# A change to a kernel

A Trainium2 kernel in raw Bass. Each change is traced through the code before it is run; then its result is given, and at the end why.

## The inputs

From the reference program:

~~~python
kernel_name = 'mk_gnn_preln_d2_gnn_r8_570a43'
~~~

The reference program's inputs, by name, type and shape:

~~~text
x: float32 [6250, 160]
src: int32 [100000]
dst: int32 [100000]
edge_attr_16: float32 [100000, 16]
edge_attr_4: float32 [100000, 4]
node_vec1: float32 [6250, 1]
L0_gnn_wm000: float32 [64, 1, 64]
L0_gnn_wm011: float32 [64, 1, 32]
L0_gnn_wm101: float32 [32, 1, 32]
L0_gnn_wm110: float32 [32, 1, 64]
L0_gnn_lm0: float32 [64, 64]
L0_gnn_lm1: float32 [32, 32]
L0_gnn_wu000: float32 [64, 64, 64]
L0_gnn_wu011: float32 [64, 32, 32]
L0_gnn_wu101: float32 [32, 64, 32]
L0_gnn_wu110: float32 [32, 32, 64]
L0_gnn_lu0: float32 [64, 64]
L0_gnn_lu1: float32 [32, 32]
L1_gnn_W_ss: float32 [64, 64]
L1_gnn_W_sv: float32 [64, 32]
L1_gnn_W_vs: float32 [32, 32]
L1_gnn_W_vv: float32 [32, 64]
L1_gnn_W_rad: float32 [160, 16]
L1_gnn_b_rad: float32 [160]
L1_gnn_L_s: float32 [64, 64]
L1_gnn_L_v: float32 [32, 32]
~~~

## The kernel

This version passes the check below. Parts that the changes do not touch are left out, as marked.

~~~python
from contextlib import ExitStack
import concourse.bass as bass
from concourse import mybir
import numpy as np
P = 128
N, E = 6250, 100000
F, S, V = 160, 64, 32
NB = -(-N // P)
NBE = NB + NB % 2
NN = NB * P
EC = -(-E // P)
EN = EC * P
SW = 2 * P
W = (EN + NB * (SW - 1)) // SW
W = -(-W // 20) * 20
Q = -(-W // P)
R0, R1 = 8, 32
# ... lines 18 to 22 left out
A0 = F + 6 * V + F
RH = 3 * V + F
XU = 3 * V + A0
TM = S + 3 * V + 3 * V
TW = TM + 3 * V
# ... lines 28 to 33 stand in the diff
HG = -(-NB // 4)
assert KC * P == A0
WB = 0
# ... lines 37 to 39 left out
WG = WF + 2 * F
W110 = WG + GZ
WC = W110 + 8 * S
WS = WC + V
C_ID, C_TRI, C_ONE, C_IOTA, C_WIN = 0, P, 2 * P, 3 * P, 4 * P
C_PAIR = 4 * P + Q
CW = C_PAIR + S
EPS = 1e-5
def program(nc, xin, rec0, rec1, key0, key1, wsmall, wscale, wbig, const, out):
    f32, i32 = mybir.dt.float32, mybir.dt.int32
    ALU, ACT, AX = mybir.AluOpType, mybir.ActivationFunctionType, mybir.AxisListType
    ds = bass.ds
    ctx = ExitStack()
    with ctx:
        ctx.enter_context(nc.allow_non_contiguous_dma(reason="short tables"))
        def sb(name, shape, dt=f32):
            return ctx.enter_context(nc.sbuf_tensor(name, shape, dt))
        def sem(name):
            return ctx.enter_context(nc.semaphore(name))
        hD = nc.dram_tensor("h_rows", [NN, RH], f32).ap()
# ... lines 60 to 67 stand in the diff
        hS = sb("hS", [P, NB, F])
        RW = (TSLOTS * XU + 2 * P) * 4
        room = sb("room", [P, RW])
        ws = sb("ws", [P, WS])
        cst = sb("cst", [P, CW])
        base = sb("base", [P, W])
        rw0 = sb("rw0", [P, PSLOTS, 4, R0], i32)
        rwz = sb("rwz", [P, 2, 4, RZ])
# ... lines 76 to 82 stand in the diff
        def early(words):
            at[0] += words
            return acc[:, at[0] - words:at[0]]
        keys, blki, blkf, rank, posi = (early(EC) for _ in range(5))
        eq = [early(EC) for _ in range(2)]
# ... lines 88 to 108 stand in the diff
        x0_t, x0_t_sb, c_mm, c_sb = sem("x0_t"), sem("x0_t_sb"), sem("c_mm"), sem("c_sb")
        dv = sem("dv")
        dv_cnt = [sem(f"dv_cnt{l}") for l in range(2)]
        dv_rank = [sem(f"dv_rank{l}") for l in range(2)]
        dv_bn = sem("dv_bn")
        piece = [[sem(f"piece{l}{h}") for h in range(2)] for l in range(2)]
# ... lines 115 to 127 stand in the diff
        wbig_in, u_x_in = sem("wbig_in"), sem("u_x_in")
        agg_c, agg_t, agg_t_sb, agg_mm, agg_sb = sem("agg_c"), sem("agg_t"), sem("agg_t_sb"), sem("agg_mm"), sem("agg_sb")
# ... lines 130 to 142 left out
        xu = room[:, 0:TSLOTS * 4 * XU].rearrange("p (s c f) -> p s c f", s=TSLOTS, c=4)
# ... lines 144 to 180 left out
        sc = late(2 * 4 * F).rearrange("p (s c f) -> p s c f", s=2, c=4)
        mg = late(2 * 4 * F).rearrange("p (s c f) -> p s c f", s=2, c=4)
        gt = late(2 * 4 * F).rearrange("p (s c f) -> p s c f", s=2, c=4)
        mq = late(2 * 4 * 6 * V).rearrange("p (s c f) -> p s c f", s=2, c=4)
        azt = late(2 * 2 * P).rearrange("p (s f) -> p s f", s=2)
        rw1 = late(PSLOTS * 4 * R1).bitcast(i32).rearrange("p (s c r) -> p s c r", s=PSLOTS, c=4)
        def loop(eng, n0, n1):
            return eng.Fori(n0, n1)
# ... lines 189 to 200 left out
        def pair_turns(eng, one):
            for s in range(PSLOTS):
                one(0, s)
            with loop(eng, 1, PTURNS - 1) as it:
                for s in range(PSLOTS):
                    one(it, s)
            for s in range(PSLOTS):
                one(PTURNS - 1, s)
        def at_least(eng, sem, value):
            if not isinstance(value, int) or value > 0:
                eng.wait_ge(sem, value)
# ... lines 212 to 219 left out
        block = ctx.enter_context(nc.Block())
        def store_positions(sp, l, part):
# ... lines 222 to 227 stand in the diff
                if not first:
                    sp.wait_ge(sent[0][h], j * (16 * CH))
                sp.dma_start(spos[:, h, :], posD[0][:, ds(k * CH, CH)]).then_inc(piece[0][h], 16)
                sp.dma_start(srec[:, h, 0:CH * R0], rec0[:, ds(k * (CH * R0), CH * R0)]).then_inc(piece[0][h], 16)
            sp.wait_ge(pos_stored, 16 * (part + 1))
            if part == 0:
                for h in range(2):
                    one(0, h, True)
            with loop(sp, *((1, EARLY // 2), (EARLY // 2, PIECES // 2))[part]) as j:
# ... lines 237 to 273 stand in the diff
                sp.dma_start(tD[ds(b * P, P), :], tS).then_inc(u_t_out, 16)
            def one(b, first):
                if not first:
                    sp.wait_ge(y_done, b)
                sp.dma_start(xb, xin[ds(b * P, P), :]).then_inc(u_x_in, 16)
                if not first:
                    rows(b - 1)
                sp.wait_ge(y_done, b + 1)
                sp.dma_start(x2D[ds(b * P, P), :], y).then_inc(u_x2_out, 16)
            one(0, True)
            with loop(sp, 1, NB) as b:
                one(b, False)
            rows(NB - 1)
        @block.sync
# ... lines 288 to 304 stand in the diff
            store_positions(sp, 0, 1)
            store_tables(0)
            send(sp, 1)
            for part in range(2):
# ... lines 309 to 321 stand in the diff
                sp.dma_start(fx[p], x2D[ds(b * P, P), :]).then_inc(f_x_in[p], 16)
# ... lines 323 to 329 stand in the diff
        @block.gpsimd
        def _(pool):
            def scatter(l, load):
                r = (R0, R1)[l]
                def one(j, h):
                    pool.wait_ge(piece[l][h], (j + 1) * 32)
                    pool.sem_inc(pool_go, 1)
                    for k in range(CH):
                        nc.gpsimd.indirect_dma_start(
                            out=eD[l], out_offset=bass.IndirectOffsetOnAxis(ap=spos[:, h, k:k + 1], axis=0),
                            in_=srec[:, h, k * r:(k + 1) * r], in_offset=None).then_inc(sent[l][h], 16)
                if load:
                    def fetch(j, h, first):
# ... lines 343 to 345 left out
                        pool.dma_start(spos[:, h, :], posD[l][:, ds(k * CH, CH)]).then_inc(piece[l][h], 16)
                        pool.dma_start(srec[:, h, 0:CH * r], rec1[:, ds(k * (CH * r), CH * r)]).then_inc(piece[l][h], 16)
# ... lines 348 to 361 left out
                else:
                    with loop(pool, 0, PIECES // 2) as j:
                        for h in range(2):
                            one(j, h)
            def rows_of(table, dst, idx, done):
                nc.gpsimd.indirect_dma_start(out=dst, out_offset=None, in_=table,
# ... lines 368 to 389 stand in the diff
            pair_turns(pool, gather1)
        @block.vector
        def _(dve):
            v = nc.vector
            class Steps:
                def __init__(self, s, start=0):
                    self.s, self.n, self.start = s, 0, start
                def inc(self, ins):
                    self.n += 1
                    ins.then_inc(self.s, 1)
                def link(self, ins):
# ... lines 401 to 415 stand in the diff
                with loop(dve, 0, NBE) as b:
                    dve.wait_ge(dv_cnt[l], b + 1)
                    v.tensor_scalar(eq[0], blkf, iota[:, ds(b, 1)], 0.0, ALU.is_equal, ALU.add,
                                    accum_out=cnt[:, ds(b, 1)]).then_inc(dv_cnt[l], 1)
                dve.wait_ge(dv_cnt[l], NBE + 1)
                c.inc(v.memset(junk[:, 0:1], 0.0))
                dve.wait_ge(dv, c.n)
# ... lines 423 to 432 stand in the diff
                    per = 4 - part
                    v.tensor_scalar(eq[0][:, 0:m], blkf[:, lo:hi], iota[:, 0:1], None, ALU.is_equal).then_inc(dv_rank[l], 1)
                    with loop(dve, 0, NBE // 2) as j:
                        for h in range(2):
# ... lines 437 to 439 left out
                            v.tensor_tensor_scan(run[h][:, 0:m], ones[:, 0:1].to_broadcast((P, m)), eq[h][:, 0:m],
                                                 off[:, ds(b, 1)], ALU.mult, ALU.add).then_inc(dv_rank[l], 1)
# ... lines 442 to 444 left out
                            v.copy_predicated(rank[:, lo:hi], eq[h][:, 0:m].bitcast(i32), run[h][:, 0:m]).then_inc(dv_rank[l], 1)
                            if part == 0:
                                v.tensor_copy(off[:, ds(b, 1)], run[h][:, m - 1:m]).then_inc(dv_rank[l], 1)
                    steps += per * NBE
# ... lines 449 to 471 stand in the diff
            ranks(0)
            dve.wait_ge(in_ws, 32)
            c.link(v.tensor_tensor(ws[:, :], ws[:, :], scl, ALU.mult))
            dve.wait_ge(in_x, 16)
            with loop(dve, 0, NB) as b:
                v.bn_stats(stats[:, ds(b, 1), :].rearrange("p b s -> p (b s)"),
                           xs[:, ds(b, 1), :].rearrange("p b s -> p (b s)")).then_inc(dv_bn, 1)
# ... lines 479 to 486 left out
            v.tensor_tensor(var, var, tmpn, ALU.add).then_inc(var_ready, 1)
            dve.wait_ge(std_ready, 1)
            c.link(v.reciprocal(rstd, tmpn))
            def over(a):
                return a.rearrange("p (b o) -> p b o", o=1).to_broadcast((P, NB, F))
            c.link(v.tensor_tensor(hS[:, :, :], xs, over(mean), ALU.subtract))
            c.link(v.tensor_tensor(hS[:, :, :], hS[:, :, :], over(rstd), ALU.mult))
# ... lines 494 to 501 stand in the diff
            def rows_in(it, s):
                return (it * (PSLOTS // TSLOTS) + s // TSLOTS + 1) * 64
# ... lines 504 to 540 stand in the diff
            def finish(b, k, first=False):
                po = ps[:, 7, 0:F]
                if k == 0:
                    dve.wait_ge(u_x_in, (b + 1) * 16)
                    v.tensor_tensor(xb, xb, hS[:, ds(b, 1), :].rearrange("p b f -> p (b f)"), ALU.add).then_inc(u_fin, 1)
                elif k == 1:
# ... lines 547 to 551 left out
                    v.scalar_tensor_tensor(y[:, S:F].rearrange("p (w k) -> p k w", k=3),
                                           o1s.rearrange("p (k w) -> p k w", k=3), 1.0 / 64,
                                           po[:, S:F].rearrange("p (w k) -> p k w", k=3), ALU.mult, ALU.add).then_inc(u_fin, 1)
                    dve.wait_ge(u_fin, b * U_FIN + 1)
                    v.tensor_tensor(y[:, 0:S], po[:, 0:S], xb[:, 0:S], ALU.add).then_inc(u_fin, 1)
                elif k == 2:
                    dve.wait_ge(u_fin, b * U_FIN + 3)
                    v.tensor_tensor(y[:, S:F], y[:, S:F], xb[:, S:F], ALU.add).then_inc(y_done, 1)
# ... lines 560 to 567 left out
                elif k == 5:
                    dve.wait_ge(u_fin, b * U_FIN + 7)
                    v.tensor_scalar(mv[:, 2:3], mv[:, 1:2], EPS, None, ALU.add).then_inc(u_var, 1)
            def normalised(b, k):
# ... lines 572 to 574 left out
                elif k == 1:
                    dve.wait_ge(u_norm, b * 2 + 1)
                    v.tensor_scalar(hb, y, mv[:, 0:1], mv[:, 3:4], ALU.subtract, ALU.mult).then_inc(u_norm, 1)
# ... lines 578 to 580 left out
            def node(b, p, first=False):
# ... lines 582 to 620 left out
                def behind(part, k):
# ... lines 622 to 664 left out
            dve.wait_ge(tab_in, 96)
# ... lines 666 to 723 stand in the diff
                at_least(dve, f_out[p], i * 16)
                v.tensor_tensor(fo[p], ps[:, 6 + p, 0:F], fx[p], ALU.add).then_inc(f_done, 1)
            def sum_h(b, p):
                at_least(dve, f_t, b - 1)
                v.tensor_tensor(fh[p], acc1[:, ds(b * F, F)], hS[:, ds(b, 1), :].rearrange("p b f -> p (b f)"),
                                ALU.add).then_inc(f_add, 1)
            def next_sum(b, p, i):
                if not (isinstance(b, int) and b == NB - 1):
                    sum_h(b + 1, 1 - p)
            sum_h(0, 0)
            output_pairs(dve, next_sum, total)
        @block.scalar
        def _(act):
            a = nc.scalar
            act.wait_ge(var_ready, 1)
            a.activation(tmpn, var, ACT.Sqrt).then_inc(std_ready, 1)
            act.wait_ge(pos_ready, 1)
            act.dma_start(keys.bitcast(i32), key1).then_inc(in_key[1], 16)
# ... lines 742 to 745 left out
            for g in range(HG):
# ... lines 747 to 751 left out
                a.activation(hC[:, 4 * g:4 * g + n, :].rearrange("p b (w k) -> p b w k", k=3),
                             ps[:, 3 + g % 2, 0:n * V].rearrange("p (b w o) -> p b w o", b=n, o=1).to_broadcast((P, n, V, 3)),
                             ACT.Copy).then_inc(c_sb, 1)
            act.wait_ge(c_sb, HG)
# ... lines 756 to 766 stand in the diff
                                        scale=rw0[:, s, c, 5:6].bitcast(f32))
                last.then_inc(scaled[0], 1)
            act.wait_ge(tab_in, 48)
            pair_turns(act, dist)
            def copy_sums(b, first=False):
# ... lines 772 to 775 left out
                a.activation(ab, acc[:, ds(b * A0, A0)], ACT.Copy).then_inc(agg_c, 1)
# ... lines 777 to 794 left out
            def copy_h2(b):
# ... lines 796 to 798 left out
                a.activation(hS[:, ds(b, 1), :].rearrange("p b f -> p (b f)"), hb, ACT.Copy).then_inc(h2_kept, 1)
# ... lines 800 to 805 left out
            def node(b, p, first=False):
                last = isinstance(b, int) and b == NB - 1
# ... lines 808 to 829 left out
                for j in range(8):
# ... lines 831 to 833 left out
                    if j == 5 and not first:
                        copy_rows(b - 1, isinstance(b, int) and b == 1)
                copy_halves(b, first)
            def copy_halves(b, first=False):
                act.wait_ge(z0_mm, b * 8 + 8)
# ... lines 839 to 845 stand in the diff
            pairs(act, node)
# ... lines 847 to 880 stand in the diff
                act.wait_ge(f_t, b + 1)
                at_least(act, f_mm, b - 1)
# ... lines 883 to 886 left out
        def _(pe):
            t = nc.tensor
            def flip(dst, src):
                return t.matmul(dst, src, ident, start=True, stop=True)
# ... lines 891 to 900 stand in the diff
                at_least(pe, x0_t_sb, g - 1)
                for b in range(4 * g, min(4 * g + 4, NB)):
                    last = flip(ps[0:S, 1 + g % 2, (b - 4 * g) * P:(b - 4 * g + 1) * P], hS[:, b, 0:S])
                last.then_inc(x0_t, 1)
            def c_rows(g):
                pe.wait_ge(x0_t_sb, g + 1)
                at_least(pe, c_sb, g - 1)
                for k in range(min(4, NB - 4 * g)):
                    last = t.matmul(ps[:, 3 + g % 2, k * V:(k + 1) * V], x0T[g % 2][0:S, k * P:(k + 1) * P], ws[0:S, WC:WC + V],
                                    start=True, stop=True)
                last.then_inc(c_mm, 1)
            x0_flips(0)
            for g in range(HG):
# ... lines 914 to 931 stand in the diff
                for k in range(KC):
                    last = turn(ps[:, 5, k * P:k * P + P], ab[:, k * P:k * P + P])
                last.then_inc(agg_t, 1)
            def aggregate(b):
                pe.wait_ge(agg_t_sb, b + 1)
                for k in range(KC):
                    last = t.matmul(ps[:, 5, 0:F], aT[:, k * P:(k + 1) * P], ws[:, WB + k * F:WB + (k + 1) * F],
                                    start=(k == 0), stop=(k == KC - 1))
                last.then_inc(agg_mm, 1)
# ... lines 941 to 958 left out
            def halves(b):
                pe.wait_ge(u0_c, b + 1)
                t.matmul(ps[:, 7, 0:S], u0s, cst[:, C_PAIR:C_PAIR + S], start=False, stop=True).then_inc(u0_mm, 1)
            def node(b, p, first=False):
                last_block = isinstance(b, int) and b == NB - 1
                def g_turned(half):
# ... lines 965 to 967 left out
                    for c in range(4):
                        for k in (0, 2):
                            last = t.matmul(ps[:, 4, c * P:c * P + P], pz[:, k * 512 + c * P:k * 512 + c * P + P], ident,
                                            start=(k == 0), stop=(k == 2))
                    last.then_inc(g_t, 1)
                def z0_turned(j):
# ... lines 974 to 976 left out
                    for c in range(4):
                        last = turn(ps[:, 2 + j % 2, c * P:c * P + P], pz[:, 512 * (j % 3) + c * P:512 * (j % 3) + c * P + P])
                    last.then_inc(z0_t, 1)
                def z0_product(j):
                    pe.wait_ge(z0_t_sb, b * 8 + j + 1)
                    for c in range(4):
                        m = j * 4 + c
                        h = m % 2 * S
                        last = t.matmul(ps[h:h + S, 4, 0:P], w000[:, m * S:(m + 1) * S], cT[j % 2][:, c * P:c * P + P],
# ... lines 986 to 1039 left out
            pe.wait_ge(t_sb, NB - 1)
            h2_flips(NB - 1)
# ... lines 1042 to 1049 stand in the diff
                                        start=(cc == 0), stop=(cc == 1))
                last.then_inc(summed[1], 1)
# ... lines 1052 to 1065 stand in the diff
                    last = t.matmul(ps[:, 2 * t2 + w, 0:GZ], azt[:, t2, w * P:(w + 1) * P], ws[:, WG:WG + GZ], start=True, stop=True)
                last.then_inc(gate_mm, 1)
# ... lines 1068 to 1081 left out
            pe.wait_ge(gate_done, PAIRS)
# ... lines 1083 to 1093 left out
def place(ws, w000, w011, w101, w110, lm0, lm1, m000, m011, m101, m110, lu0, lu1, ss, sv, vs, vv, rad, bias, ls, lv, one_c=None):
# ... lines 1095 to 1133 left out
def kernel(**inputs):
# ... lines 1135 to 1139 left out
    one = lambda shape, value: _np.full(shape, value, _np.float32)
# ... lines 1141 to 1178 left out
~~~

## The check

Each version is built for the chip and then run in the instruction-level simulator with its race detector on. The run must end, and the outputs must be finite and agree with the reference within bounds. A version can fail by a data race, a semaphore race, a deadlock, NaN or inf, wrong values, a read of memory that it has not written, or a refusal by the build. The simulator fills memory that was never written with NaN and refuses most reads of bytes that still belong to an earlier tile.

## Change 1, to the kernel above

~~~diff
--- before.py
+++ after.py
@@ -28,6 +28,11 @@
 PSLOTS, TSLOTS = 10, 5
 PAIRS = W // 2
 PTURNS = PAIRS // PSLOTS
+HALF = PSLOTS // 2
+LEAD = 6
+DUM = 20
+FILLS = W * SW // (P * DUM)
+assert FILLS * P * DUM == W * SW and HALF == TSLOTS
 assert PTURNS * PSLOTS == PAIRS and PSLOTS % TSLOTS == 0 and PSLOTS % 2 == 0
 GZ = 2 * F + 2 * S
 KC = A0 // P
@@ -60,8 +65,8 @@
         tD = nc.dram_tensor("t_rows", [NN, TW], f32).ap()
         x2D = nc.dram_tensor("x2_rows", [NN, F], f32).ap()
         posD = [nc.dram_tensor(f"pos{l}", [P, EC], i32).ap() for l in range(2)]
-        eD = [nc.dram_tensor(f"sorted{l}", [EN + SW, r], i32).ap() for l, r in ((0, R0), (1, R1))]
-        tabD = [nc.dram_tensor(f"windows{l}", [2, Q * P], i32).ap() for l in range(2)]
+        eD = [nc.dram_tensor(f"sorted{l}", [W * SW, r], i32).ap() for l, r in ((0, R0), (1, R1))]
+        tabD = [nc.dram_tensor(f"windows{l}", [1, Q * P], i32).ap() for l in range(2)]
         baseD = [nc.dram_tensor(f"bases{l}", [1, Q * P], f32).ap() for l in range(2)]
         acc = sb("acc", [P, NB * A0])
         acc1 = acc[:, 0:NB * F]
@@ -76,7 +81,7 @@
         srec = sb("srec", [P, 2, CH * R1], i32)
         spos = sb("spos", [P, 2, CH], i32)
         keyp = sb("keyp", [P, TSLOTS, 4])
-        tab = sb("tab", [P, 2 * W], i32)
+        tab = sb("tab", [P, LEAD + W], i32)
         ps = ctx.enter_context(nc.psum_tensor("ps", [P, 8, 512], f32))
         ident, tri, ones, iota = (cst[:, c:c + P] for c in (C_ID, C_TRI, C_ONE, C_IOTA))
         at = [0]
@@ -88,21 +93,21 @@
         run = [early(EC) for _ in range(2)]
         scl = early(WS)
         xs = early(NB * F).rearrange("p (b f) -> p b f", f=F)
-        tail = early(2 * R1).bitcast(i32)
+        dummy = [early(DUM * r).bitcast(i32) for r in (R0, R1)]
         hC = early(NB * 3 * V).rearrange("p (b f) -> p b f", f=3 * V)
         x0T = [early(4 * P) for _ in range(2)]
-        cnt, off, tot, incl, exc, nwin, nwi, wend, pad, mask, junk = (early(NBE) for _ in range(11))
+        cnt, off, tot, exc, nwin, nwi, wend, mask, junk = (early(NBE) for _ in range(9))
         stats = early(NB * 6).rearrange("p (b s) -> p b s", s=6)
         mean, var, tmpn, rstd = (early(NB) for _ in range(4))
-        wb_, wst, wpad, wbase = (early(Q) for _ in range(4))
-        wsti, wbi = (early(Q).bitcast(i32) for _ in range(2))
+        wb_, wbase = (early(Q) for _ in range(2))
+        wbi = early(Q).bitcast(i32)
         assert at[0] <= NB * A0
         in_key = [sem(f"in_key{l}") for l in range(2)]
         in_x, in_c, in_ws = sem("in_x"), sem("in_c"), sem("in_ws")
         cnt_ready, off_ready = sem("cnt_ready"), sem("off_ready")
         pos_ready, pos_stored = sem("pos_ready"), sem("pos_stored")
         tabs_ready, tabs_stored = sem("tabs_ready"), sem("tabs_stored")
-        tail_ready, tail_stored = sem("tail_ready"), sem("tail_stored")
+        dummy_ready, filled = sem("dummy_ready"), [sem(f"filled{l}") for l in range(2)]
         var_ready, std_ready = sem("var_ready"), sem("std_ready")
         h_ready, h_stored = sem("h_ready"), sem("h_stored")
         acc_clear = sem("acc_clear")
@@ -115,13 +120,14 @@
         sent = [[sem(f"sent{l}{h}") for h in range(2)] for l in range(2)]
         tab_in = sem("tab_in")
         pool_go = sem("pool_go")
-        rec_in = [[sem(f"rec_in{l}{s}") for s in range(PSLOTS)] for l in range(2)]
+        rec_in = [[sem(f"rec_in{l}{h}") for h in range(2)] for l in range(2)]
         row_in = [[sem(f"row_in{l}{s}") for s in range(TSLOTS)] for l in range(2)]
         key_done = [sem(f"key_done{l}") for l in range(2)]
         scaled = [sem(f"scaled{l}") for l in range(2)]
         built = [sem(f"built{l}") for l in range(2)]
         summed = [sem(f"summed{l}") for l in range(2)]
         added = [sem(f"added{l}") for l in range(2)]
+        added_first = [sem(f"added_first{l}") for l in range(2)]
         attr_in, attr_t, attr_c, gate_mm, gate_done = sem("attr_in"), sem("attr_t"), sem("attr_c"), sem("gate_mm"), sem("gate_done")
         rwz_clear = sem("rwz_clear")
         e_mul, z_sum, v_add, s_add, msg = sem("e_mul"), sem("z_sum"), sem("v_add"), sem("s_add"), sem("msg")
@@ -222,6 +228,11 @@
             lo, hi = ((0, EARLY * CH), (EARLY * CH, EC))[part]
             sp.wait_ge(pos_ready, 2 * l + part + 1)
             sp.dma_start(posD[l][:, lo:hi], posi[:, lo:hi].bitcast(i32)).then_inc(pos_stored, 16)
+        def fill(eng, l):
+            eng.wait_ge(dummy_ready, l + 1)
+            r = (R0, R1)[l]
+            eng.dma_start(eD[l].rearrange("(p n m) r -> p n (m r)", p=P, m=DUM),
+                          dummy[l].rearrange("p (o f) -> p o f", o=1).to_broadcast((P, FILLS, DUM * r))).then_inc(filled[l], 16)
         def send(sp, part):
             def one(j, h, first):
                 k = j * 2 + h
@@ -237,37 +248,25 @@
                 for h in range(2):
                     one(j, h, False)
         def load_tables(sp, l):
-            sp.wait_ge(tabs_stored, 48 * (l + 1))
+            sp.wait_ge(tabs_stored, 32 * (l + 1))
             if l == 1:
-                sp.wait_ge(added[0], W)
-            sp.dma_start(tab[0:1, 0:W], tabD[l][0:1, 0:W]).then_inc(tab_in, 16)
-            sp.dma_start(tab[0:1, W:2 * W], tabD[l][1:2, 0:W]).then_inc(tab_in, 16)
+                sp.wait_ge(added[0], PAIRS)
+            sp.dma_start(tab[0:1, 0:LEAD], tabD[l][0:1, 0:LEAD]).then_inc(tab_in, 16)
+            sp.dma_start(tab[0:1, LEAD:LEAD + W], tabD[l][0:1, 0:W]).then_inc(tab_in, 16)
             sp.dma_start(base[:, :], baseD[l][0:1, 0:W].to_broadcast((P, W))).then_inc(tab_in, 16)
-            sp.wait_ge(tab_in, 48 * (l + 1))
-            sp.wait_ge(tail_stored, 32)
             for h in range(2):
                 sp.wait_ge(sent[l][h], 16 * CH * (PIECES // 2))
-        def windows0(sp):
-            def one(it, s):
-                q = it * PSLOTS + s
-                for w in range(2):
-                    start = sp.value_load(tab[0:1, ds(q * 2 + w, 1)], min_val=0, max_val=EN)
-                    if w == 0:
-                        at_least(sp, summed[0], q - PSLOTS + 1)
-                    sp.dma_start(rw0[:, s, 2 * w:2 * w + 2, :].rearrange("p c r -> p (c r)"),
-                                 eD[0][ds(start, SW), :].rearrange("(p c) r -> p (c r)", c=2)).then_inc(rec_in[0][s], 16)
-            pair_turns(sp, one)
-        def windows1(sp):
-            def one(it, s):
-                q = it * PSLOTS + s
-                for w in range(2):
-                    start = sp.value_load(tab[0:1, ds(q * 2 + w, 1)], min_val=0, max_val=EN)
-                    if w == 0:
-                        at_least(sp, scaled[1], q - PSLOTS + 1)
-                        at_least(sp, e_mul, q - PSLOTS + 1)
-                    sp.dma_start(rw1[:, s, 2 * w:2 * w + 2, :].rearrange("p c r -> p (c r)"),
-                                 eD[1][ds(start, SW), :].rearrange("(p c) r -> p (c r)", c=2)).then_inc(rec_in[1][s], 16)
-            pair_turns(sp, one)
+        def records(sp, l, rw, used):
+            def one(it, h):
+                at_least(sp, used, it * PSLOTS + (h - 1) * HALF)
+                sp.dma_start(rw[:, h * HALF:(h + 1) * HALF, :, :].rearrange("p s (w c) r -> p (s w) (c r)", w=2),
+                             eD[l][ds((it * 2 + h) * (HALF * 2 * SW), HALF * 2 * SW), :].rearrange("(q p c) r -> p q (c r)", p=P, c=2)
+                             ).then_inc(rec_in[l][h], 16)
+            for h in range(2):
+                one(0, h)
+            with loop(sp, 1, PTURNS) as it:
+                for h in range(2):
+                    one(it, h)
         def nodes_io(sp):
             def rows(b):
                 sp.wait_ge(t_sb, b + 1)
@@ -288,17 +287,13 @@
         def _(sp):
             sp.dma_start(keys.bitcast(i32), key0).then_inc(in_key[0], 16)
             sp.dma_start(cst[:, :], const).then_inc(in_c, 16)
+            fill(sp, 0)
             sp.dma_start(xs, xin.rearrange("(b p) f -> p b f", p=P)).then_inc(in_x, 16)
             sp.dma_start(ws[:, :], wsmall).then_inc(in_ws, 16)
             sp.dma_start(scl, wscale).then_inc(in_ws, 16)
-            sp.wait_ge(tail_ready, 3)
-            for l, r in ((0, R0), (1, R1)):
-                sp.dma_start(eD[l][EN:EN + SW, :].rearrange("(p c) r -> p (c r)", c=2),
-                             tail[:, 0:2 * r]).then_inc(tail_stored, 16)
             def store_tables(l):
                 sp.wait_ge(tabs_ready, l + 1)
-                sp.dma_start(tabD[l][0, :].rearrange("(q p) -> p q", p=P), wsti).then_inc(tabs_stored, 16)
-                sp.dma_start(tabD[l][1, :].rearrange("(q p) -> p q", p=P), wbi).then_inc(tabs_stored, 16)
+                sp.dma_start(tabD[l][0, :].rearrange("(q p) -> p q", p=P), wbi).then_inc(tabs_stored, 16)
                 sp.dma_start(baseD[l][0, :].rearrange("(q p) -> p q", p=P), wbase).then_inc(tabs_stored, 16)
             store_positions(sp, 0, 0)
             send(sp, 0)
@@ -309,13 +304,13 @@
                 store_positions(sp, 1, part)
             store_tables(1)
             load_tables(sp, 0)
-            windows0(sp)
+            records(sp, 0, rw0, summed[0])
             sp.wait_ge(summed[0], PAIRS)
             sp.dma_start(room[:, 0:S * S // 2 + V * V], wbig).then_inc(wbig_in, 16)
             nodes_io(sp)
             sp.wait_ge(u_t_out, 16 * NB)
             load_tables(sp, 1)
-            windows1(sp)
+            records(sp, 1, rw1, v_add)
             sp.wait_ge(u_x2_out, 16 * NB)
             def load(b, p, i):
                 at_least(sp, f_done, b - 1)
@@ -323,7 +318,7 @@
             def store(b, p, i):
                 sp.wait_ge(f_done, b + 1)
                 sp.dma_start(out[ds(b * P, P), :], fo[p]).then_inc(f_out[p], 16)
-            sp.wait_ge(added[1], W)
+            sp.wait_ge(added[1], PAIRS)
             output_pairs(sp, load, store)
             sp.wait_ge(f_out[0], 16 * (NB - NB // 2))
             sp.wait_ge(f_out[1], 16 * (NB // 2))
@@ -368,22 +363,25 @@
                                              in_offset=bass.IndirectOffsetOnAxis(ap=idx, axis=0)).then_inc(done, 16)
             def gather0(it, s):
                 q = it * PSLOTS + s
-                pool.wait_ge(rec_in[0][s], (it + 1) * 32)
+                if s % HALF == 0:
+                    pool.wait_ge(rec_in[0][s // HALF], (it + 1) * 16)
                 at_least(pool, summed[0], q - TSLOTS + 1)
                 pool.sem_inc(pool_go, 1)
                 for c in range(4):
                     rows_of(hD, xu[:, s % TSLOTS, c, 0:RH], rw0[:, s, c, 0:1], row_in[0][s % TSLOTS])
             def gather1(it, s):
                 q = it * PSLOTS + s
-                pool.wait_ge(rec_in[1][s], (it + 1) * 32)
-                at_least(pool, e_mul, q - TSLOTS + 1)
-                at_least(pool, scaled[1], q - TSLOTS + 1)
+                if s % HALF == 0:
+                    pool.wait_ge(rec_in[1][s // HALF], (it + 1) * 16)
+                at_least(pool, v_add, q - TSLOTS + 1)
                 pool.sem_inc(pool_go, 1)
                 for c in range(4):
                     rows_of(tD, tb[:, s % TSLOTS, c, :], rw1[:, s, c, 0:1], row_in[1][s % TSLOTS])
+            pool.wait_ge(filled[0], 16)
             scatter(0, False)
             pool.wait_ge(h_stored, 48)
             pair_turns(pool, gather0)
+            pool.wait_ge(filled[1], 16)
             scatter(1, True)
             pool.wait_ge(u_t_out, 16 * NB)
             pool.wait_ge(u_x2_out, 16 * NB)
@@ -401,15 +399,14 @@
                     self.inc(ins)
                     dve.wait_ge(self.s, self.start + self.n)
             c = Steps(dv)
-            c.inc(v.memset(tail, 0))
-            dve.wait_ge(dv, 1)
-            for k in (1, R0 + 1, R1 + 1):
-                v.memset(tail[:, k:k + 1], 2 * NN).then_inc(tail_ready, 1)
+            for l, r in ((0, R0), (1, R1)):
+                c.link(v.memset(dummy[l], 0))
+                v.memset(dummy[l].rearrange("p (m r) -> p m r", r=r)[:, :, 1:2], 2 * NN).then_inc(dummy_ready, 1)
             def ranks(l):
                 dve.wait_ge(in_key[l], 16)
                 if l:
                     dve.wait_ge(pos_stored, 32)
-                    dve.wait_ge(tabs_stored, 48)
+                    dve.wait_ge(tabs_stored, 32)
                 c.link(v.tensor_scalar(blki.bitcast(i32), keys.bitcast(i32), 7, None, ALU.arith_shift_right))
                 c.link(v.tensor_copy(blkf, blki.bitcast(i32)))
                 v.memset(junk[:, 2:3], 0.0).then_inc(dv_cnt[l], 1)
@@ -423,10 +420,14 @@
                 v.memset(junk[:, 0:1], 0.0).then_inc(cnt_ready, 1)
                 dve.wait_ge(off_ready, l + 1)
                 c.link(v.tensor_copy(tot, ps[:, 0, 64:64 + NBE]))
-                c.link(v.tensor_tensor_scan(incl, ones[:, 0:NBE], tot, 0.0, ALU.mult, ALU.add))
-                c.link(v.tensor_tensor(exc, incl, tot, ALU.subtract))
+                c.link(v.tensor_scalar(nwin, tot, float(SW - 1), None, ALU.add))
+                c.link(v.tensor_copy(nwi.bitcast(i32), nwin))
+                c.link(v.tensor_scalar(nwi.bitcast(i32), nwi.bitcast(i32), SW.bit_length() - 1, None, ALU.arith_shift_right))
+                c.link(v.tensor_copy(nwin, nwi.bitcast(i32)))
+                c.link(v.tensor_tensor_scan(wend, ones[:, 0:NBE], nwin, 0.0, ALU.mult, ALU.add))
+                c.link(v.tensor_tensor(exc, wend, nwin, ALU.subtract))
+                c.link(v.tensor_scalar(exc, exc, float(SW), -1.0, ALU.mult, ALU.add))
                 c.link(v.tensor_tensor(off, exc, ps[:, 0, 0:NBE], ALU.add))
-                c.link(v.tensor_scalar(off, off, -1.0, None, ALU.add))
                 steps = 1
                 for part, (lo, hi) in enumerate(((0, EARLY * CH), (EARLY * CH, EC))):
                     m = hi - lo
@@ -449,23 +450,12 @@
                     dve.wait_ge(dv_rank[l], steps)
                     steps += 1
                     v.tensor_copy(posi[:, lo:hi].bitcast(i32), rank[:, lo:hi]).then_inc(pos_ready, 1)
-                c.link(v.tensor_scalar(nwin, tot, float(SW - 1), None, ALU.add))
-                c.link(v.tensor_copy(nwi.bitcast(i32), nwin))
-                c.link(v.tensor_scalar(nwi.bitcast(i32), nwi.bitcast(i32), SW.bit_length() - 1, None, ALU.arith_shift_right))
-                c.link(v.tensor_copy(nwin, nwi.bitcast(i32)))
-                c.link(v.tensor_tensor_scan(wend, ones[:, 0:NBE], nwin, 0.0, ALU.mult, ALU.add))
-                c.link(v.scalar_tensor_tensor(pad, nwin, float(SW), tot, ALU.mult, ALU.subtract))
                 for q in range(Q):
                     i = cst[:, C_WIN + q:C_WIN + q + 1]
                     c.link(v.tensor_scalar(mask[:, 0:NB], wend[:, 0:NB], i, None, ALU.is_le))
                     c.link(v.tensor_reduce(wb_[:, q:q + 1], mask[:, 0:NB], AX.X, ALU.add))
-                    c.link(v.tensor_tensor(mask[:, 0:NB], mask[:, 0:NB], pad[:, 0:NB], ALU.mult))
-                    c.link(v.tensor_reduce(wpad[:, q:q + 1], mask[:, 0:NB], AX.X, ALU.add))
-                c.link(v.scalar_tensor_tensor(wst, cst[:, C_WIN:C_WIN + Q], float(SW), wpad, ALU.mult, ALU.subtract))
-                c.link(v.tensor_scalar(wst, wst, float(EN), None, ALU.min))
                 c.link(v.tensor_scalar(wb_, wb_, float(NB - 1), None, ALU.min))
                 c.link(v.tensor_scalar(wbase, wb_, -float(P), None, ALU.mult))
-                c.link(v.tensor_copy(wsti, wst))
                 c.link(v.tensor_copy(wbi, wb_))
                 v.memset(junk[:, 1:2], 0.0).then_inc(tabs_ready, 1)
             dve.wait_ge(in_c, 16)
@@ -494,8 +484,9 @@
             v.tensor_scalar(hS[:, :, :], hS[:, :, :], 0.0, None, ALU.max).then_inc(h_ready, 1)
             ranks(1)
             dve.wait_ge(pos_stored, 64)
-            dve.wait_ge(tabs_stored, 96)
-            dve.wait_ge(tail_stored, 32)
+            dve.wait_ge(tabs_stored, 64)
+            dve.wait_ge(filled[0], 16)
+            dve.wait_ge(filled[1], 16)
             dve.wait_ge(h_stored, 48)
             c.link(v.memset(acc[:, :], 0.0))
             dve.wait_ge(tab_in, 48)
@@ -504,37 +495,41 @@
             def one_hot(dst, key, n):
                 return v.tensor_tensor(dst, iota.rearrange("p (o f) -> p o f", o=1).to_broadcast((P, n, P)),
                                        key.rearrange("p (c o) -> p c o", o=1).to_broadcast((P, n, P)), ALU.is_equal)
-            def block_of(w):
-                return dve.value_load(tab[0:1, ds(w + W, 1)], min_val=0, max_val=NB - 1)
-            def products(it, s, behind):
+            def blocks_of(pair, n):
+                _, numbers = nc.values_load_multi_w_load_instructions(
+                    tab[0:1, ds(pair * 2 + LEAD, 2 * n)], engines=(mybir.EngineType.DVE,), min_val=0, max_val=NB - 1,
+                    skip_runtime_bounds_check_because="the table's numbers are clamped to NB - 1 where they are made")
+                return numbers
+            def add0(q, s, w, block):
+                if w == 0:
+                    dve.wait_ge(summed[0], q + 1)
+                    at_least(dve, added[0], q)
+                else:
+                    dve.wait_ge(added_first[0], q + 1)
+                a = acc[:, ds(block * A0, A0)]
+                v.tensor_tensor(a, a, ps[:, 2 * (s % 2) + w, :], ALU.add).then_inc((added_first, added)[w][0], 1)
+            numbers0 = [None] * HALF
+            def edges0(it, s):
                 q, t5 = it * PSLOTS + s, s % TSLOTS
+                behind = not (isinstance(it, int) and it == 0 and s == 0)
+                if s % HALF == 0:
+                    v10 = blocks_of(q - 1, HALF)
+                    numbers0[:] = [v10[2 * k:2 * k + 2] for k in range(HALF)]
                 dve.wait_ge(row_in[0][t5], rows_in(it, s))
                 rr = rw0[:, s, :, 2:5].bitcast(f32).rearrange("p c (o k) -> p c o k", o=1).to_broadcast((P, 4, 2 * V, 3))
                 v.tensor_tensor(xu[:, t5, :, RH:RH + 6 * V].rearrange("p c (g k) -> p c g k", k=3),
-                                xu[:, t5, :, 0:6 * V].rearrange("p c (g k) -> p c g k", k=3), rr, ALU.mult).then_inc(built[0], 1)
-                blocks = []
+                                xu[:, t5, :, 0:6 * V].rearrange("p c (g k) -> p c g k", k=3), rr, ALU.mult)
                 if behind:
-                    blocks.append(block_of(q * 2 - 2))
-                dve.wait_ge(key_done[0], (q + 1) * 2)
-                at_least(dve, summed[0], q - 1)
+                    add0(q - 1, s - 1, 0, numbers0[t5][0])
+                dve.wait_ge(key_done[0], q + 1)
                 one_hot(oh[:, s % 2, :, :], keyp[:, t5, :], 4).then_inc(built[0], 1)
                 if behind:
-                    blocks.append(block_of(q * 2 - 1))
-                return blocks
-            def add0(q, s, blocks):
-                dve.wait_ge(summed[0], q + 1)
-                for w in range(2):
-                    a = acc[:, ds(blocks[w] * A0, A0)]
-                    at_least(dve, added[0], q * 2 + w)
-                    v.tensor_tensor(a, a, ps[:, 2 * (s % 2) + w, :], ALU.add).then_inc(added[0], 1)
-            def edges0(it, s):
-                behind = not (isinstance(it, int) and it == 0 and s == 0)
-                blocks = products(it, s, behind)
-                if behind:
-                    add0(it * PSLOTS + s - 1, s - 1, blocks)
+                    add0(q - 1, s - 1, 1, numbers0[t5][1])
             pair_turns(dve, edges0)
-            add0(PAIRS - 1, PSLOTS - 1, [block_of(W - 2), block_of(W - 1)])
-            dve.wait_ge(added[0], W)
+            last_two = blocks_of(PAIRS - 1, 1)
+            for w in range(2):
+                add0(PAIRS - 1, PSLOTS - 1, w, last_two[w])
+            dve.wait_ge(added[0], PAIRS)
             dve.wait_ge(wbig_in, 16)
             v.tensor_scalar(w000, w000, 5120.0 ** -0.5, None, ALU.mult).then_inc(w000_scaled, 1)
             U_DVE, U_FIN = 5, 7
@@ -666,58 +661,64 @@
             dve.wait_ge(h2_kept, NB)
             v.memset(rwz[:, :, :, :], 0.0).then_inc(rwz_clear, 1)
             c.link(v.memset(acc1, 0.0))
-            def front(it, s, behind):
+            def add1(q, s, w, block):
+                if w == 0:
+                    dve.wait_ge(summed[1], q + 1)
+                    at_least(dve, added[1], q)
+                else:
+                    dve.wait_ge(added_first[1], q + 1)
+                a = acc1[:, ds(block * F, F)]
+                v.tensor_tensor(a, a, ps[:, 4 + s % 2, w * F:w * F + F], ALU.add).then_inc((added_first, added)[w][1], 1)
+            def vectors(q, s):
+                t2 = s % 2
+                dve.wait_ge(scaled[1], q + 1)
+                v.tensor_tensor(mg[:, t2, :, S:F], mq[:, t2, :, 0:3 * V], sc[:, t2, :, S:F], ALU.add).then_inc(v_add, 1)
+            def scalars(q, s):
+                t2 = s % 2
+                dve.wait_ge(gate_done, q + 1)
+                v.tensor_tensor(mg[:, t2, :, 0:S].rearrange("p (w c) u -> p w c u", w=2),
+                                ps[:, 2 * t2:2 * t2 + 2, 2 * F:GZ].rearrange("p w (c u) -> p w c u", c=2),
+                                sc[:, t2, :, 0:S].rearrange("p (w c) u -> p w c u", w=2), ALU.add).then_inc(s_add, 1)
+            def messages(q, s):
+                dve.wait_ge(s_add, q + 1)
+                v.tensor_tensor(mg[:, s % 2, :, :], mg[:, s % 2, :, :], gt[:, s % 2, :, :], ALU.mult).then_inc(msg, 1)
+            numbers1 = [None] * HALF
+            def edges1(it, s):
                 q, t2, t5 = it * PSLOTS + s, s % 2, s % TSLOTS
+                start = isinstance(it, int) and it == 0
+                if s % HALF == 0:
+                    v10 = blocks_of(q - 3, HALF)
+                    numbers1[:] = [v10[2 * k:2 * k + 2] for k in range(HALF)]
                 ev = rw1[:, s, :, 3:6].bitcast(f32).rearrange("p c (o d) -> p c o d", o=1).to_broadcast((P, 4, 2 * V, 3))
                 dve.wait_ge(row_in[1][t5], rows_in(it, s))
                 at_least(dve, v_add, q - 1)
-                at_least(dve, z_sum, q - 1)
                 v.tensor_tensor(mq[:, t2, :, :].rearrange("p c (v d) -> p c v d", d=3),
                                 tb[:, t5, :, F:TW].rearrange("p c (v d) -> p c v d", d=3), ev, ALU.mult).then_inc(e_mul, 1)
-                blocks = []
-                if behind:
-                    blocks.append(block_of(q * 2 - 6))
-                dve.wait_ge(key_done[1], (q + 1) * 2)
+                dve.wait_ge(key_done[1], q + 1)
                 at_least(dve, summed[1], q - TSLOTS + 1)
                 one_hot(oh1[:, t5, :, :], keyp[:, t5, :], 4).then_inc(built[1], 1)
-                if behind:
-                    blocks.append(block_of(q * 2 - 5))
                 dve.wait_ge(e_mul, q + 1)
                 at_least(dve, attr_t, q - 1)
                 v.tensor_reduce(rwz[:, t2, :, R1:RZ], mq[:, t2, :, 3 * V:6 * V].rearrange("p c (v d) -> p c v d", d=3),
                                 AX.X, ALU.add).then_inc(z_sum, 1)
-                return blocks
-            def gated(q, s):
-                t2 = s % 2
-                dve.wait_ge(scaled[1], q + 1)
-                at_least(dve, summed[1], q - 1)
-                v.tensor_tensor(mg[:, t2, :, S:F], mq[:, t2, :, 0:3 * V], sc[:, t2, :, S:F], ALU.add).then_inc(v_add, 1)
-                dve.wait_ge(gate_done, q + 1)
-                v.tensor_tensor(mg[:, t2, :, 0:S].rearrange("p (w c) u -> p w c u", w=2),
-                                ps[:, 2 * t2:2 * t2 + 2, 2 * F:GZ].rearrange("p w (c u) -> p w c u", c=2),
-                                sc[:, t2, :, 0:S].rearrange("p (w c) u -> p w c u", w=2), ALU.add).then_inc(s_add, 1)
-                dve.wait_ge(v_add, q + 1)
-                dve.wait_ge(s_add, q + 1)
-                v.tensor_tensor(mg[:, t2, :, :], mg[:, t2, :, :], gt[:, t2, :, :], ALU.mult).then_inc(msg, 1)
-            def add1(q, s, blocks):
-                dve.wait_ge(summed[1], q + 1)
+                if not (start and s < 3):
+                    add1(q - 3, s - 3, 0, numbers1[t5][0])
+                if not (start and s < 1):
+                    vectors(q - 1, s - 1)
+                    scalars(q - 1, s - 1)
+                if not (start and s < 3):
+                    add1(q - 3, s - 3, 1, numbers1[t5][1])
+                if not (start and s < 1):
+                    messages(q - 1, s - 1)
+            pair_turns(dve, edges1)
+            vectors(PAIRS - 1, PSLOTS - 1)
+            scalars(PAIRS - 1, PSLOTS - 1)
+            messages(PAIRS - 1, PSLOTS - 1)
+            last_six = blocks_of(PAIRS - 3, 3)
+            for k in (3, 2, 1):
                 for w in range(2):
-                    a = acc1[:, ds(blocks[w] * F, F)]
-                    at_least(dve, added[1], q * 2 + w)
-                    v.tensor_tensor(a, a, ps[:, 4 + s % 2, w * F:w * F + F], ALU.add).then_inc(added[1], 1)
-            def edges1(it, s):
-                q = it * PSLOTS + s
-                start = isinstance(it, int) and it == 0
-                blocks = front(it, s, not (start and s < 3))
-                if not (start and s < 1):
-                    gated(q - 1, s - 1)
-                if not (start and s < 3):
-                    add1(q - 3, s - 3, blocks)
-            pair_turns(dve, edges1)
-            gated(PAIRS - 1, PSLOTS - 1)
-            for k in (3, 2, 1):
-                add1(PAIRS - k, PSLOTS - k, [block_of(W - 2 * k), block_of(W - 2 * k + 1)])
-            dve.wait_ge(added[1], W)
+                    add1(PAIRS - k, PSLOTS - k, w, last_six[2 * (3 - k) + w])
+            dve.wait_ge(added[1], PAIRS)
             def total(b, p, i):
                 dve.wait_ge(f_mm, b + 1)
                 dve.wait_ge(f_x_in[p], i * 16 + 16)
@@ -756,11 +757,13 @@
             act.dma_start(rows[:, :, 0:3 * V], hC).then_inc(h_stored, 16)
             def dist(it, s):
                 q, t5 = it * PSLOTS + s, s % TSLOTS
-                act.wait_ge(rec_in[0][s], (it + 1) * 32)
-                at_least(act, built[0], 2 * (q - TSLOTS + 1))
+                if s % HALF == 0:
+                    act.wait_ge(rec_in[0][s // HALF], (it + 1) * 16)
+                at_least(act, built[0], q - TSLOTS + 1)
                 for w in range(2):
-                    a.activation(keyp[:, t5, 2 * w:2 * w + 2], rw0[:, s, 2 * w:2 * w + 2, 1:2].rearrange("p c o -> p (c o)"),
-                                 ACT.Identity, bias=base[:, ds(q * 2 + w, 1)]).then_inc(key_done[0], 1)
+                    last = a.activation(keyp[:, t5, 2 * w:2 * w + 2], rw0[:, s, 2 * w:2 * w + 2, 1:2].rearrange("p c o -> p (c o)"),
+                                        ACT.Identity, bias=base[:, ds(q * 2 + w, 1)])
+                last.then_inc(key_done[0], 1)
                 act.wait_ge(row_in[0][t5], (it * (PSLOTS // TSLOTS) + s // TSLOTS + 1) * 64)
                 for c in range(4):
                     last = a.activation(xu[:, t5, c, RH + 6 * V:XU], xu[:, t5, c, 3 * V:RH], ACT.Copy,
@@ -839,7 +842,7 @@
                 if not first:
                     act.wait_ge(u0_mm, b)
                 a.activation(u0s, ps[:, 4, 0:P], ACT.Copy).then_inc(u0_c, 1)
-            act.wait_ge(added[0], W)
+            act.wait_ge(added[0], PAIRS)
             copy_sums(0, True)
             copy_aggregates(0, 0, True)
             copy_factors(0, 0)
@@ -847,34 +850,42 @@
             std(NB - 1)
             copy_h2(NB - 1)
             copy_rows(NB - 1)
-            def scales(it, s):
+            def attributes(it, s):
                 q, t2, t5 = it * PSLOTS + s, s % 2, s % TSLOTS
-                act.wait_ge(rec_in[1][s], (it + 1) * 32)
+                if s % HALF == 0:
+                    act.wait_ge(rec_in[1][s // HALF], (it + 1) * 16)
                 at_least(act, attr_t, q - 1)
                 a.activation(rwz[:, t2, :, 6:23], rw1[:, s, :, 6:23].bitcast(f32), ACT.Copy).then_inc(attr_in, 1)
                 at_least(act, built[1], q - TSLOTS + 1)
                 for w in range(2):
-                    a.activation(keyp[:, t5, 2 * w:2 * w + 2], rw1[:, s, 2 * w:2 * w + 2, 1:2].rearrange("p c o -> p (c o)"),
-                                 ACT.Identity, bias=base[:, ds(q * 2 + w, 1)]).then_inc(key_done[1], 1)
+                    last = a.activation(keyp[:, t5, 2 * w:2 * w + 2], rw1[:, s, 2 * w:2 * w + 2, 1:2].rearrange("p c o -> p (c o)"),
+                                        ACT.Identity, bias=base[:, ds(q * 2 + w, 1)])
+                last.then_inc(key_done[1], 1)
+            def scales(it, s):
+                q, t2, t5 = it * PSLOTS + s, s % 2, s % TSLOTS
                 act.wait_ge(row_in[1][t5], (it * (PSLOTS // TSLOTS) + s // TSLOTS + 1) * 64)
                 at_least(act, s_add, q - 1)
-                at_least(act, v_add, q - 1)
                 for c in range(4):
                     last = a.activation(sc[:, t2, c, :], tb[:, t5, c, 0:F], ACT.Copy, scale=rw1[:, s, c, 2:3].bitcast(f32))
                 last.then_inc(scaled[1], 1)
             def edges1(it, s):
                 q, t2 = it * PSLOTS + s, s % 2
+                more = not (isinstance(it, int) and it == PTURNS - 1 and s == PSLOTS - 1)
+                ahead = it + (s + 1) // PSLOTS, (s + 1) % PSLOTS
                 act.wait_ge(attr_t, q + 1)
                 at_least(act, gate_mm, q - 1)
                 a.activation(azt[:, t2, :], ps[:, 6 + t2, 0:2 * P], ACT.Copy).then_inc(attr_c, 1)
-                if not (isinstance(it, int) and it == PTURNS - 1 and s == PSLOTS - 1):
-                    scales(it + (s + 1) // PSLOTS, (s + 1) % PSLOTS)
+                if more:
+                    attributes(*ahead)
                 act.wait_ge(gate_mm, q + 1)
                 at_least(act, msg, q - 1)
                 a.activation(gt[:, t2, :, :].rearrange("p (w c) f -> p w (c f)", w=2), ps[:, 2 * t2:2 * t2 + 2, 0:2 * F],
                              ACT.Sigmoid).then_inc(gate_done, 1)
+                if more:
+                    scales(*ahead)
             act.wait_ge(tab_in, 96)
             act.wait_ge(rwz_clear, 1)
+            attributes(0, 0)
             scales(0, 0)
             pair_turns(act, edges1)
             def sum_t(b, p, i):
@@ -891,10 +902,11 @@
             def turn(dst, src):
                 return t.transpose(dst, src, ident)
             pe.wait_ge(in_c, 16)
-            for l in range(2):
+            def offsets(l):
                 pe.wait_ge(cnt_ready, l + 1)
                 t.matmul(ps[:, 0, 0:NBE], tri, cnt, start=True, stop=True)
                 t.matmul(ps[:, 0, 64:64 + NBE], ones, cnt, start=True, stop=True).then_inc(off_ready, 1)
+            offsets(0)
             pe.wait_ge(h_ready, 1)
             pe.wait_ge(in_ws, 32)
             def x0_flips(g):
@@ -914,18 +926,19 @@
                 if g + 1 < HG:
                     x0_flips(g + 1)
                 c_rows(g)
+            offsets(1)
             def sums(it, s):
                 q, t5 = it * PSLOTS + s, s % TSLOTS
-                pe.wait_ge(built[0], (q + 1) * 2)
+                pe.wait_ge(built[0], q + 1)
                 pe.wait_ge(scaled[0], q + 1)
-                at_least(pe, added[0], q * 2 - 2)
+                at_least(pe, added[0], q - 1)
                 for w in range(2):
                     for cc in range(2):
                         last = t.matmul(ps[:, 2 * (s % 2) + w, :], oh[:, s % 2, 2 * w + cc, :], xu[:, t5, 2 * w + cc, 3 * V:XU],
                                         start=(cc == 0), stop=(cc == 1))
                 last.then_inc(summed[0], 1)
             pair_turns(pe, sums)
-            pe.wait_ge(added[0], W)
+            pe.wait_ge(added[0], PAIRS)
             pe.wait_ge(wbig_in, 16)
             def sums_t(b):
                 pe.wait_ge(agg_c, b + 1)
@@ -1042,8 +1055,7 @@
             rows(NB - 1)
             def sums1(q, s):
                 pe.wait_ge(msg, q + 1)
-                pe.wait_ge(built[1], q + 1)
-                at_least(pe, added[1], q * 2 - 2)
+                at_least(pe, added[1], q - 1)
                 for w in range(2):
                     for cc in range(2):
                         last = t.matmul(ps[:, 4 + s % 2, w * F:w * F + F], oh1[:, s % TSLOTS, 2 * w + cc, :], mg[:, s % 2, 2 * w + cc, :],
@@ -1052,14 +1064,14 @@
             def edges1(it, s):
                 q, t2 = it * PSLOTS + s, s % 2
                 start = isinstance(it, int) and it == 0
+                if not (start and s < 2):
+                    sums1(q - 2, s - 2)
                 pe.wait_ge(z_sum, q + 1)
                 pe.wait_ge(attr_in, q + 1)
                 at_least(pe, attr_c, q - 1)
                 for w in range(2):
                     last = flip(ps[:, 6 + t2, w * P:(w + 1) * P], rwz[:, t2, 2 * w:2 * w + 2, :].rearrange("p c r -> p (c r)"))
                 last.then_inc(attr_t, 1)
-                if not (start and s < 2):
-                    sums1(q - 2, s - 2)
                 pe.wait_ge(attr_c, q + 1)
                 at_least(pe, s_add, q - 1)
                 for w in range(2):
~~~

### Trace

1. The diff, in order.
- Constants: HALF=5, LEAD=6, DUM=20, FILLS. W=440, PAIRS=220, PTURNS=22, Q=4, NB=49, NBE=50, EC=782, EN=100096.
- DRAM: `eD` becomes W*SW=112640 rows; `tabD` has one row. SBUF `tab` becomes LEAD+W=446 words.
- Early space: `tail`, `incl`, `pad`, `wst`, `wpad`, `wsti` go; `dummy` comes.
- Semaphores: `tail_*` go; `dummy_ready`, `filled[0..1]` and `added_first` come; `rec_in` is per half.
- Sync helpers: `fill`, `load_tables`, `records`.
- Sync body: `fill(sp, 0)`, fewer table stores, a new count in the wait on `added[1]`.
- Pool: half-based `rec_in` waits, `pool.wait_ge(filled[0], 16)`, `pool.wait_ge(filled[1], 16)`.
- Vector: dummy memsets, window-aligned offsets, `filled` waits, block numbers in tens, `add0`/`add1` split, layer 1 reordered.
- Scalar: one `key_done` per pair, `attributes` split from `scales`.
- Tensor: `offsets(1)` moved, `sums1` moved forward, counts halved.

2. Constants. 100096+49*255=112591, divided by 256 gives 439, rounded up to 440. 440*256=112640, and 128*20*44=112640, so FILLS=44 and the assert holds. HALF=TSLOTS=5. These asserts pass.

3. Early space. 9*782=7038, `xs` 7840, `dummy` 20*8+20*32=800, `hC` 4704, `x0T` 1024, nine NBE arrays 450, `stats` 294, four NB arrays 196, three Q arrays 12: 22358 words plus WS. The limit is 49*512=25088, so WS may be 2730. WF stands in left-out lines, so the total cannot be formed. WS is WF+320+448+512+32, and WF up to 1418 fits. Nothing printed shows an overflow.

4. Is each position inside the new `eD`? `wend` is the scan of ceil(tot/256); `exc` becomes (wend-nwin)*256-1, and the prefix from bank 0 is added. For block 0 this starts at -1, and the inclusive running count makes the first record 0, as the former `off - 1` did. If the 96 padding edges form block 49, real blocks take at most floor((100000+12495)/256)=439 windows and padding one more: 440. The padding keys are not printed.

5. Dummy records. `c.link(v.memset(dummy[l], 0))` completes before the strided memset raises `dummy_ready`. For l=0, `eng.wait_ge(dummy_ready, 1)` orders the DMA after the key column is written. The source repeats along a step-0 middle dimension, which a source may do; the destination `[128,44,160]` names each element once. It makes 5632 runs of 640 bytes over 16 engines, far below 65,535 each. The fill of layer 0 is sound, and `pool.wait_ge(filled[0], 16)` holds the scatter behind it.

6. Who raises `filled[1]`? The only increment of either semaphore is in `fill`: `.then_inc(filled[l], 16)`. Calls to `fill` in the diff: the Sync body has `fill(sp, 0)`. The Sync hunk at old 309 has none, nor do the Pool hunks, the Vector hunks, the Scalar hunks (old 756, 839, 847) or the Tensor hunks. Could an unprinted line call `fill(act, 1)`? `fill` and `filled` are introduced by this diff, so unchanged lines of the earlier passing kernel cannot make that call. Could an added line be hidden between hunks? Offsets between headers agree: -309/+304 to -323/+318 stays -5; -368/+363 adds three lines, and -401/+399 is -2; -839/+842 adds none, and -847/+850 is +3. No addition hides between those hunks. `filled[1]` stays at 0.

7. Following the waiters. Vector runs `ranks(0)`, normalisation, `h_ready`, `ranks(1)`, `pos_stored` 64, `tabs_stored` 64, `filled[0]` 16, then `dve.wait_ge(filled[1], 16)`. The value is 0 and no instruction can raise it. Vector stops before `c.link(v.memset(acc[:, :], 0.0))`. Pool finishes `scatter(0, False)`, waits `h_stored` 48 and enters `gather0`, where `summed[0]` for q=5 needs at least 1; that needs PE, which waits on `built[0]` from Vector. Pool has its own wait on `filled[1]` later. All engines end blocked.

8. Does anything stop earlier? `offsets(1)` on PE now follows the `x0_flips`/`c_rows` loop. Vector's `ranks(1)` needs `off_ready` 2; PE reaches it after `h_ready`, which Vector raised before `ranks(1)`, and after `c_sb`/`x0_t_sb` from Scalar. Scalar needs `var_ready` and `pos_ready`, both raised earlier. No cycle here. Bank 0 is written by `offsets(1)` only after `cnt_ready` 2, when Vector has finished with layer 0's values; the flips use banks 1 to 4. Vector reads bank 0 after `off_ready` 2 and PE's next bank 0 write waits for `built[0]`. No collision.

9. Table stores. `tabs_stored` now gets 2*16 per layer; `ranks(1)` waits 32 and the end waits 64. `load_tables` waits 32*(l+1). For layer 0 Sync reaches it after `store_tables(1)`, so 64 have been awaited by nobody but issued; a wait of 32 could be met by a mixture. However, `ranks(1)` waits for 32 before it raises `tabs_ready` 2, so layer 0's pair has landed before layer 1's stores are issued. The count closes.

10. Block numbers. At q=0 `blocks_of(-1, 5)` reads columns 4..13, at q=215 columns 434..443, at the end `blocks_of(219, 1)` columns 444..445 of 446. Layer 1 at q=0 reads 0..9, and `last_six` 440..445. Columns 0..5 are written by the first `tab` load. All in range and written. `numbers1[t5]` names pair q-3, as wanted.

11. Record reads. `records` at (it,h) needs `used` >= 10*it+5*(h-1): it=1,h=0 gives 5, the pairs of half 0; it=21,h=1 gives 210. The count matches. `rearrange("(q p c) r -> p q (c r)")` gives 10 windows of 256 rows. It sits behind layer 0's scatter semaphores.

12. Layer 1 of the dummy fill also lacks its data: `records` would read unwritten rows of `eD[1]`. That read lies behind the `filled[1]` waits and is never reached.

13. Weighing. The build-time items (steps 3 and 10, the multi-load call with its clamped range) show no fault in printed lines. Up to the stop no unordered access was found. The wait on `filled[1]` is unsatisfiable on every schedule, so the forecast is a hang in Vector before the accumulator is cleared, with the other engines queued behind it.

Verdict before the run: it deadlocks (chance of passing: 3 in 100).

### Result

The version deadlocked.

~~~text
DeadlockException: Deadlock detected!
simulate(): machine quiescent with 17 timeline(s) still parked — deadlock:
  core 0 I-2051: parked on SemWait { wait: SyncWait { sync_type: semaphore, id: 113, ant_name: Some("filled1"), wait_mode: sem_ge_imm, wait_value: Some(16), wait_reg: None }, receive_overhead_ns: 11 }
  core 0 I-4823: parked on SemWait { wait: SyncWait { sync_type: semaphore, id: 157, ant_name: Some("built0"), wait_mode: sem_ge_imm, wait_value: Some(1), wait_reg: None }, receive_overhead_ns: 8 }
  core 0 I-507: parked on SemWait { wait: SyncWait { sync_type: semaphore, id: 159, ant_name: Some("summed0"), wait_mode: sem_ge_imm, wait_value: Some(1), wait_reg: None }, receive_overhead_ns: 8 }
[cut]
~~~

## Trying a fix

Step 6 found it: I-2051 is Vector's `dve.wait_ge(filled[1], 16)`, parked because no `fill` call passes layer 1. The `built0` and `summed0` waits for 1 are its followers, as step 7 says. The repair must issue that DMA; Scalar can do so before `var_ready`.

~~~diff
--- before.py
+++ after.py
@@ -737,4 +737,5 @@
         def _(act):
             a = nc.scalar
+            fill(act, 1)
             act.wait_ge(var_ready, 1)
             a.activation(tmpn, var, ACT.Sqrt).then_inc(std_ready, 1)
~~~

Vector raises `dummy_ready` to 2 before `ranks(0)`, so the added call cannot block Scalar, and its DMA raises `filled[1]` to exactly 16. Pool waits for that before `scatter(1, True)`, and Vector before clearing `acc`, which covers `dummy[1]`. The `FILLS` arithmetic holds for 32-word records too. The main risk is a second fault in the reordered layer loops, which the first run never reached; their printed counts and buffer reuse appear to close. Chance of passing: 88 in 100.

The patched version failed with a data race.

~~~text
RaceCondition: Single-core race (core 0)
WRITE(acc) without proper synchronization with prior op READ(acc) which is PE instruction #8068, but this WRITE is only synchronized with PE instructions through #8067.
Prior Instruction I-8014 :  PE Matmult wait:S[added1]>=216 out=[dt.float32@ps_set+2560:[[4096, 128], [1, 160]]] in=[dt.float32@acc_set+19360:[[25088, 128], [1, 160]], dt.float32@acc_set+15904:[[25088, 128], [1, 128]]] start_tensor_calc=True stop_tensor_calc=False tile_size=(128, 128) tile_position=(0, 0) 
Current Instruction I-4574 : DVE TensorTensor wait:S[scaled1]>=220 out=[dt.float32@acc_set+19424:[[25088, 128], [160, 4], [1, 96]]] in=[dt.float32@acc_set+22048:[[25088, 128], [192, 4], [1, 96]], dt.float32@acc_set+18144:[[25088, 128], [160, 4], [1, 96]]] op=AluOpType.add  update:S[v_add]++1
~~~

### A second try, on top of the first

The first fault is gone: layer 1 ran to its tail, where a hidden one shows. I-8014 waits `added1` >= 216, the `q - 1` of `sums1(217)`, and reads `mg` slot 1 at 19360. I-4574 waits `scaled1` >= 220: it is `vectors(PAIRS - 1, ...)`, pair 219, writing that slot from column 64 on. Within `edges1`, `add1(q - 3)` waits `summed[1]` >= q - 2 before `vectors(q - 1)`. At the last turn that gives only 217, and the tail writes pair 219 before any `add1(217)`. The change dropped the old `at_least(dve, summed[1], q - 1)` from `gated`, which gave 218 here. The repair must supply 218 in the tail; the loop already covers itself. Layer 0's printed tail only reads sums after its own `summed[0]` wait.

~~~diff
--- before.py
+++ after.py
@@ -712,4 +712,5 @@
                     messages(q - 1, s - 1)
             pair_turns(dve, edges1)
+            dve.wait_ge(summed[1], PAIRS - 2)
             vectors(PAIRS - 1, PSLOTS - 1)
             scalars(PAIRS - 1, PSLOTS - 1)
~~~

`PAIRS - 2` is 218, raised by the last matmul of `sums1(217)`, so every earlier PE read of that `mg` slot is covered. The wait can be met: `sums1(217)` needs `msg` 218 and `added[1]` 216, both raised in or before the turn of pair 218. `scalars` and `messages` of pair 219 follow behind it, and pair 218's slot was covered by 217. What remains is the output phase, partly in left-out lines. Chance of passing: 89 in 100.

The patched version passed the check.

The last run confirms both repairs in the simulator; the patched version was not run on a chip. Both cure. The second only keeps `vectors(219)` from overwriting the `mg` slot that `sums1(217)` still reads. Restoring `at_least(dve, summed[1], q - 1)` in `vectors`, or issuing the fill from Sync, would serve too. The first forecast's "buffer reuse appear to close" was false: the tail lacked a wait. In the second cause, "only reads sums" is false: `add0` also writes `acc`.

## Why change 1 failed

A `wait_ge` needs increments that reach its count and that can run without the wait having passed; the rule comes from the code. Before the change, one Sync loop over both layers raised `tail_stored`, so its wait for 32 could be met. A chip would hang too.

The second rule is that a buffer that two compute engines share may be rewritten only where some chain of waits or explicit drains orders the write after every earlier reader, in the unrolled tail as in the loop. The wait on `scaled[1]` does not stand in for it: 220 there implies `gate_mm` 219, which PE issues before `sums1(217)`.

The trace in hindsight. The forecast was right. Step 6 decided it by searching for every call of `fill`, and step 7 followed the stop correctly. Step 8 has one false detail: "the flips use banks 1 to 4"; `x0_flips` writes banks 1 and 2, and `c_rows` writes 3 and 4. Its conclusion about bank 0 stands. Step 9 is loose in "awaited by nobody": Vector has `dve.wait_ge(tabs_stored, 64)`, and it is Sync that has not waited for 64. Its conclusion about the count stands too. Step 3 rested on the unseen WF and step 4 on unseen padding keys; the patched version keeps those lines, so both doubts close for the check. The trace never tested the tail order of `vectors` against `sums1(217)`, the race that the second run reported.

To carry over. When a change adds a helper that raises a per-layer semaphore, list its calls and match each wait to one. When a wait is dropped because a neighbouring step in a loop implies it, check that the unrolled tail keeps that step ahead or waits for the count itself.
